# A change to a kernel

A Trainium2 kernel in Tile. Each change is traced through the code before it is run; then its result is given, and at the end why.

## The inputs

The reference program's inputs, by name, type and shape:

~~~text
L0_attn_x: float32 [4, 1024, 256]
L0_attn_W_state: float32 [256, 256]
L0_attn_b_state: float32 [256]
L0_attn_W_gate: float32 [256, 256]
L0_attn_b_gate: float32 [256]
L0_ffn_n1_w: float32 [256]
L0_ffn_n2_w: float32 [256]
L0_ffn_wq: float32 [256, 256]
L0_ffn_wk: float32 [256, 256]
L0_ffn_wv: float32 [256, 256]
L0_ffn_wo: float32 [256, 256]
L0_ffn_qn_w: float32 [16]
L0_ffn_kn_w: float32 [16]
L0_ffn_gate_w: float32 [4, 256]
L0_ffn_e0_up: float32 [512, 256]
L0_ffn_e0_down: float32 [256, 512]
L0_ffn_e1_w1: float32 [512, 256]
L0_ffn_e1_w2: float32 [512, 256]
L0_ffn_e1_down: float32 [256, 512]
L0_ffn_e2_l1: float32 [512, 256]
L0_ffn_e2_l2: float32 [512, 512]
L0_ffn_e2_l3: float32 [512, 512]
L0_ffn_e2_l4: float32 [256, 512]
L0_ffn_e3_down: float32 [256, 256]
L0_ffn_e3_up: float32 [512, 256]
L0_ffn_e3_out: float32 [256, 512]
~~~

## The kernel

This version passes the check below. Parts that the changes do not touch are left out, as marked.

~~~python
from contextlib import ExitStack
import concourse.bass as bass
import concourse.tile as tile
from concourse import mybir
from concourse.masks import make_identity
from concourse._compat import with_exitstack
F32 = mybir.dt.float32
U32 = mybir.dt.uint32
I32 = mybir.dt.int32
BF16 = mybir.dt.bfloat16
AF = mybir.ActivationFunctionType
ALU = mybir.AluOpType
AX = mybir.AxisListType
PSUM = bass.MemoryType.PSUM
DRAM = bass.MemoryType.DRAM
P = 128
B, T, C = 4, 1024, 256
NCC = C // P
NI = T // P
H, HD = 16, 16
NHC = 4
NT = B * NI
M = 64
CO = C - M
E = 4
HID = 512
NHID = HID // P
# ... lines 28 to 33 stand in the diff
FMAX = 3.4028234663852886e38
NEG = -3.0e38
@with_exitstack
def kernel_body(
    ctx: ExitStack,
    tc: tile.TileContext,
    x: bass.AP,
    w_sg: bass.AP,
    vecs: bass.AP,
    w_qk: bass.AP,
    w_v: bass.AP,
    w_o: bass.AP,
    w_gate: bass.AP,
    e0_up: bass.AP,
    e0_down: bass.AP,
    e1_w1: bass.AP,
    e1_w2: bass.AP,
    e1_down: bass.AP,
    e2_l1: bass.AP,
    e2_l2: bass.AP,
    e2_l3: bass.AP,
    e2_l4: bass.AP,
    e3_down: bass.AP,
    e3_up: bass.AP,
    e3_out: bass.AP,
    out: bass.AP,
):
    nc = tc.nc
    const = ctx.enter_context(tc.tile_pool(name="const", bufs=1))
    dram = ctx.enter_context(tc.tile_pool(name="dram", bufs=1, space=DRAM))
    row_d = dram.tile([TOKENS + 1, ROW], F32, name="row_d")
    ident = const.tile([P, P], F32, name="ident")
    make_identity(nc, ident)
    mhalf = const.tile([P, 2 * H], F32, name="mhalf")
    nc.gpsimd.memset(mhalf, -0.5)
    vec = const.tile([P, 10], F32, name="vec")
# ... lines 70 to 73 left out
    hb_g = const.tile([P, NCC], F32, name="hb_g")
    nc.vector.tensor_scalar_mul(hb_g, vec[:, 6:8], 0.5)
    route = dict(
        ids=const.tile([P, LISTS], U32, name="ids"),
        counts=const.tile([1, KINDS], I32, name="counts"),
    )
    keys = const.tile([P, B, NHC * T], F32, name="keys")
    values = const.tile([P, B, NI * H * (HD + 1)], F32, name="values")
    weights, e_weights = {}, []
    for arena, group in (
        (keys[:, 0], dict(u0=e0_up, d0=e0_down, u1=e1_w1, v1=e1_w2)),
        (values[:, 0], dict(u3=e3_up)),
        (keys[:, 1], dict(l1=e2_l1, l2=e2_l2, d1=e1_down)),
        (keys[:, 2], dict(b3=e3_down, l3=e2_l3, l4=e2_l4, d3=e3_out)),
    ):
        at, loads = 0, []
        for name, ap in group.items():
            k, n = ap.shape[0] // P, ap.shape[1]
            weights[name] = arena[:, at : at + k * n].rearrange("p (k n) -> p k n", k=k)
            loads.append((weights[name], ap, name in ("u0", "u1", "v1", "l1", "b3")))
# ... lines 94 to 105 stand in the diff
    def __init__(self):
        self.at = float("inf")
class Slots:
    def __init__(self, tiles):
        self.tiles = tiles
        self.free = [0.0] * len(tiles)
    def best(self):
        n = min(range(len(self.free)), key=lambda n: self.free[n])
        return n, self.free[n]
class Banks:
    def __init__(self, pairs, single):
        self.pairs, self.one = pairs, single
        self.free = [0.0] * 7
    def pick(self, n_pairs):
        if n_pairs:
            order = sorted(range(3), key=lambda p: self.when([2 * p, 2 * p + 1]))
            return [[2 * p, 2 * p + 1] for p in order[:n_pairs]]
        return [[min((6, 5, 4), key=lambda b: (self.free[b], -b))]]
    def when(self, banks):
        return max(self.free[b] for b in banks)
    def tile(self, banks):
        if len(banks) == 2:
            return self.pairs[banks[0] // 2]
        b = banks[0]
        return self.one if b == 6 else self.pairs[b // 2][:, b % 2, :]
class Op:
    def __init__(self, eng, cost, prio, reads=(), slots=(), pairs=None, lag=0.0, either=(), ahead=0.0):
        self.eng, self.cost, self.prio, self.reads = eng, cost, prio, reads
        self.slots, self.pairs, self.lag, self.either = slots, pairs, lag, either
        self.ahead = ahead
class Plan:
    HOP = 0.03
    def __init__(self, banks):
        self.banks = banks
        self.clock = dict.fromkeys(("PE", "ACT", "DVE", "POOL", "SP"), 0.0)
        self.end = 0.0
        self.events = {}
    def ev(self, *key):
        return self.events.setdefault(key, Ready())
# ... lines 145 to 156 left out
    def done(self, *key):
        self.ev(*key).at = self.end
    def give(self, *what):
        for w in what:
            if isinstance(w[0], Slots):
                w[0].free[w[1]] = self.end + self.HOP
            else:
                for b in w:
                    self.banks.free[b] = self.end + self.HOP
    def run(self, streams):
        waiting = {}
        for n, s in enumerate(streams):
            op = next(s, None)
            if op is not None:
                waiting[n] = op
        while waiting:
            best = None
            for n, op in waiting.items():
                t = self.start(op)
                key = (t - op.ahead, op.prio, n)
                if best is None or key < best[0]:
                    best = (key, n, op, t)
            _, n, op, t = best
            assert t < float("inf"), "streams wait for each other"
            got = []
            for s in op.slots:
                k, _ = s.best()
                s.free[k] = float("inf")
                got.append((s, k))
            if op.pairs is not None:
                for banks in self.banks.pick(op.pairs):
                    for b in banks:
                        self.banks.free[b] = float("inf")
                    got.append(banks)
            self.clock[op.eng] = t + op.cost
            self.end = t + op.cost + op.lag
            try:
                waiting[n] = streams[n].send(got)
# ... lines 195 to 203 stand in the diff
    ctx.enter_context(tc.manual_schedule())
    wp = ctx.enter_context(tc.tile_pool(name="wp", bufs=1))
# ... lines 206 to 237 stand in the diff
    mask = wp.tile([P, P], BF16, name="mask")
    low = wp.tile([P, E, E], F32, name="low")
    nlow = wp.tile([P, E, E], F32, name="nlow")
    earlier = wp.tile([P, P], F32, name="earlier")
    every = wp.tile([P, P], F32, name="every")
    base = wp.tile([P, KINDS], F32, name="base")
    first = wp.tile([P, KINDS], F32, name="first")
    number = wp.tile([P, NI, B], F32, name="number")
    ramp = wp.tile([P, LISTS], F32, name="ramp")
    listed = wp.tile([P, LISTS], F32, name="listed")
    kT = keys.rearrange("p b (h t) -> p b h t", h=NHC)
# ... lines 249 to 255 stand in the diff
        nc.vector.tensor_copy(ident_h, ident)
        nc.vector.memset(av, 0.0)
        nc.vector.memset(qn_s, 1.0)
        for s in range(4):
# ... lines 260 to 270 stand in the diff
            nc.vector.memset(p, 0.0)
            nc.vector.memset(p[:, 1, :, HD : HD + 1], 1.0)
        for cc in range(NCC):
            yield Op("DVE", 1.1, 50.0)
            nc.vector.tensor_scalar_mul(wqk[:, cc, :], wqk[:, cc, :], n1_w[:, cc : cc + 1])
            nc.vector.tensor_scalar_mul(wv[:, cc, :], wv[:, cc, :], n1_w[:, cc : cc + 1])
            nc.vector.tensor_scalar_mul(wg[:, cc, :], wg[:, cc, :], n2_w[:, cc : cc + 1])
        for h in range(0, H, 4):
            yield Op("DVE", 1.2, 50.0)
            for b in range(B):
                nc.vector.memset(v_all[:, b, :, h : h + 4, HD : HD + 1], 1.0)
        nc.vector.memset(low, 0.0)
# ... lines 283 to 286 left out
        yield Op("POOL", 1.5, -1.0)
        nc.gpsimd.memset(mask, 0.0)
        nc.gpsimd.affine_select(
            out=mask, in_=mask, pattern=[[-1, P]],
            compare_op=ALU.is_ge, fill=NEG, base=0, channel_multiplier=1,
        )
        nc.gpsimd.memset(earlier, 1.0)
        nc.gpsimd.affine_select(
            out=earlier, in_=earlier, pattern=[[1, P]],
            compare_op=ALU.is_gt, fill=0.0, base=0, channel_multiplier=-1,
        )
        nc.gpsimd.memset(every, 1.0)
        for k in range(KINDS):
            nc.gpsimd.memset(first[:, k : k + 1], float(k * TOKENS))
        nc.gpsimd.tensor_copy(base, first)
        nc.gpsimd.iota(
            number, pattern=[[-P, NI], [-T, B]], base=TOKENS, channel_multiplier=-1,
            allow_small_or_imprecise_dtypes=True,
        )
        nc.gpsimd.iota(
            ramp, pattern=[[1, LISTS]], base=0, channel_multiplier=0,
# ... lines 308 to 351 left out
    def inputs():
        for i in range(NI):
            xc, = yield Op("SP", 0.1, 0.0, slots=[xcs], lag=3.5)
# ... lines 355 to 359 left out
    def projections():
        for i in range(NI):
# ... lines 362 to 388 left out
            parts = [(0, 0), (0, 1), (1, 0), (1, 1)]
# ... lines 390 to 422 left out
    def recurrence():
        prev = None
        for i in range(NI):
            while i not in st_of:
                yield Op("POOL", 0.0, -9.0, [ev("st", i)])
            st = sts.tiles[st_of[i][1]]
# ... lines 429 to 447 left out
    def before():
        for i in range(NI):
# ... lines 450 to 458 left out
            st, g = sts.tiles[st_of[i][1]], gs.tiles[g_of[i][1]]
# ... lines 460 to 527 left out
            for b in range(B):
                tok = slice(b * P, (b + 1) * P)
                rb = r3[:, b : b + 1]
                pad, pb = yield Op(
# ... lines 532 to 574 left out
            for b in range(B):
                yield Op("DVE", 0.8, prio + b)
                pad = pads.tiles[pad_of[i, b][1]]
# ... lines 578 to 590 left out
                nc.scalar.activation(
                    kT[:, b, :, i * P : (i + 1) * P],
                    banks.tile(pb).rearrange("p (h q) -> p h q", q=P),
# ... lines 594 to 602 left out
    def heads_T(prio, pad, side, reads, want=()):
        *got, pb = yield Op("PE", 0.6, prio, reads, want, pairs=0, lag=0.2)
        flat = pad.rearrange("p s h d -> p s (h d)")
        for hc in range(NHC):
            nc.tensor.transpose(
                banks.tile(pb)[:, hc * P : (hc + 1) * P],
# ... lines 609 to 611 left out
    def queries(prio, q, pb, reads):
        yield Op("ACT", 0.69, prio, reads)
        nc.scalar.activation(
            q[0].tiles[q[1]], banks.tile(pb).rearrange("p (h q) -> p h q", q=P),
# ... lines 616 to 621 left out
    tiles = [(i, b) for i in range(NI) for b in range(B)]
# ... lines 623 to 629 left out
    def scores():
# ... lines 631 to 638 left out
        def weigh(step, p, pb):
            n, i, b, hc, g, k0, k1, at = step
# ... lines 641 to 652 left out
        def look(step, p, pb):
            n, i, b, hc, g, k0, k1, at = step
# ... lines 655 to 666 left out
        while na < len(mine) or nl < len(next_):
# ... lines 668 to 672 left out
            if not todo:
                waits = [ev("q2", *mine[na][0][1:3])] if na < len(mine) else []
                if nl < len(next_):
                    waits.append(ev("q1", *next_[nl][0][1:3]))
# ... lines 677 to 686 left out
            at = min(step[7] - 1.05 * (kind == "s") for kind, step, _ in todo)
# ... lines 688 to 691 left out
            parts = [
# ... lines 693 to 701 left out
            for (kind, step, p), pb in zip(todo, pbs):
                n, i, b, hc, g, k0, k1, at = step
                if kind == "s" and k1 > i:
                    o = (i - k0) * P
                    for j in range(2):
                        nc.tensor.matmul(
                            banks.tile(pb)[:, j, o : o + P], lhsT=ident_h, rhs=mask,
# ... lines 709 to 721 left out
    def look_maxima():
        for n, i, b, hc, g, k0, k1, at in steps:
# ... lines 724 to 727 left out
            for p in (1, 0):
# ... lines 729 to 731 left out
                nc.vector.tensor_reduce(
                    nm[:, g, h : h + 2], banks.tile(pb)[:, :, :w], AX.X, ALU.max, negate=True
                )
                give(pb)
            if (hc, k1) == (NHC - 1, i + 1):
                yield Op("DVE", 0.18, at - 1.05)
                pad = pads.tiles[pad_of[i, b][1]]
# ... lines 739 to 744 left out
    def look_queries():
        for n, (i, b) in enumerate(tiles):
            while (i, b) not in pad_of:
                yield Op("PE", 0.0, n - 0.9, [ev("max", i, b)])
            pad = pads.tiles[pad_of[i, b][1]]
            q, pb = yield from heads_T(n - 0.9, pad, 0, [ev("max", i, b)], [q2s])
            give(pad_of[i, b])
            done("pq2", i, b)
            yield from queries(n - 0.9, q, pb, [ev("pq2", i, b)])
            q2_of[i, b] = q
            done("q2", i, b)
    def exps():
        for n, i, b, hc, g, k0, k1, at in steps:
            key = (i, b, hc, g)
            of_step["ex", key] = []
            for p in range(2):
                ex, = yield Op(
                    "ACT", 0.2 + 1.67e-3 * (k1 - k0) * P, at, [ev("sT", key, p)], [exs]
                )
                e = exs.tiles[ex[1]]
                w = (k1 - k0) * P
                pb = of_step["sT", key, p]
                nc.scalar.activation(
                    e.rearrange("p j k q -> p j (k q)")[:, :, :w],
                    banks.tile(pb)[:, :, :w], AF.Exp,
                )
                give(pb)
                done("e", key, p)
                of_step["ex", key].append(ex)
    def masks():
        for n, i, b, hc, g, k0, k1, at in steps:
            key = (i, b, hc, g)
            for p in range(2):
                if k1 > i:
                    yield Op("POOL", 0.42, at, [ev("e", key, p)])
                    e = exs.tiles[of_step["ex", key][p][1]]
                    d = e[:, :, i - k0, :]
                    nc.gpsimd.affine_select(
                        out=d, in_=d, pattern=[[0, 2], [1, P]],
                        compare_op=ALU.is_ge, fill=0.0, base=0, channel_multiplier=-1,
                    )
                    done("ex", key, p)
    def sums():
        for n, i, b, hc, g, k0, k1, at in steps:
            key = (i, b, hc, g)
            which = "ex" if k1 > i else "e"
            reads = [ev(which, key, 0), ev(which, key, 1), ev("v", i)]
            if (hc, g) == (0, 0) and n:
                reads.append(ev("av free", n - 1))
            yield Op("PE", 0.24 * (k1 - k0) + 0.2, at - 0.3, reads, lag=0.2)
            ex = of_step["ex", key]
            for kb in range(k0, k1):
                for j in range(4):
                    nc.tensor.matmul(
                        av[32 * j : 32 * j + HD + 1, hc, :],
                        lhsT=v_all[:, b, kb, 4 * hc + j, :],
                        rhs=exs.tiles[ex[j // 2][1]][:, j % 2, kb - k0, :],
                        start=(kb == 0), stop=(kb == i),
                    )
# ... lines 804 to 811 stand in the diff
            done("av free", n)
            row, pb = yield Op(
                "PE", 0.6, prio, [ev("av free", n)], [rows], pairs=0, lag=0.2
            )
            pa = banks.tile(pb)
            for hc in range(NHC):
                nc.tensor.transpose(pa[:, hc * P : (hc + 1) * P], avT[:, hc, :], ident)
            done("pa", n)
            yield Op("DVE", 0.7, prio, [ev("pa", n)])
            pa = pa.rearrange("p (h d) -> p h d", d=32)
            rs = stat.tile([P, H, 1], F32, tag="rs", name="rs")
            nc.vector.reciprocal(rs, pa[:, :, HD : HD + 1])
            ao = rows.tiles[row[1]]
            nc.vector.tensor_tensor(
                ao.rearrange("p (h d) -> p h d", d=HD), pa[:, :, 0:HD],
                rs.to_broadcast([P, H, HD]), ALU.mult,
# ... lines 828 to 830 left out
            to, pb = yield Op("PE", 0.4, prio, [ev("ao", n)], [tees], pairs=0, lag=0.2)
            pt = banks.tile(pb)[:, : NCC * P].rearrange("p (k t) -> p k t", t=P)
            for cc in range(NCC):
                nc.tensor.transpose(pt[:, cc, :], ao[:, cc * P : (cc + 1) * P], ident)
# ... lines 835 to 838 left out
            nc.scalar.copy(aoT, pt)
            give(pb)
            done("aoT", n)
            pb, = yield Op("PE", 0.8, prio, [ev("aoT", n)], pairs=0, lag=0.2)
            po = banks.tile(pb)[:, :CO]
            for cc in range(NCC):
                nc.tensor.matmul(
                    po, lhsT=aoT[:, cc, :], rhs=wo[:, cc, :],
                    start=(cc == 0), stop=(cc == NCC - 1),
                )
            give(to)
            done("po", n)
            yield Op("DVE", 0.36, prio, [ev("po", n)])
            xn = xns.tiles[xn_of[i][1]]
# ... lines 853 to 860 stand in the diff
            for b in range(B):
                row, = yield Op("ACT", 0.6, prio, [ev("x2", i, b)], [rows])
                xn = xns.tiles[xn_of[i][1]]
                nc.scalar.activation(
                    rows.tiles[row[1]], xn[:, b, :], AF.Square, accum_out=ss[:, b : b + 1]
                )
                give(row)
            done("ss2", i)
            x2 = [ev("x2", i, b) for b in range(B)]
            yield Op("SP", 0.1, prio, x2, lag=3.0)
            nc.sync.dma_start(of_chunk(i, 0, C), xn)
            yield Op("POOL", 1.1, prio, [ev("ss2", i)])
            wr = stat.tile([P, B, E + 1], F32, tag="wr", name="wr", bufs=1)
            z4 = stat.tile([P, B], F32, tag="z4", name="z4")
            nc.gpsimd.tensor_scalar(z4, ss, 1.0 / C, RMS_EPS, ALU.mult, ALU.add)
# ... lines 876 to 882 left out
            nc.scalar.copy(xfT, psum_t)
            give(pt)
            done("xfT", i)
            pb, = yield Op("PE", 1.0, prio, [ev("xfT", i)], pairs=0, lag=0.2)
            pl = banks.tile(pb)[:, : B * E].rearrange("p (b e) -> p b e", e=E)
            for b in range(B):
                for cc in range(NCC):
                    nc.tensor.matmul(
                        pl[:, b, :], lhsT=xfT[:, cc, b * P : (b + 1) * P], rhs=wg[:, cc, :],
                        start=(cc == 0), stop=(cc == NCC - 1),
# ... lines 893 to 895 left out
            yield Op("DVE", 1.5, prio, [ev("pl", i), ev("r4", i)])
# ... lines 897 to 912 left out
            pr = sm("pr")
# ... lines 914 to 918 left out
            kind = sm("kind", (P, B, KINDS))
            at = 0
# ... lines 921 to 945 left out
            nc.vector.tensor_tensor(kind, kind, cs[:, 0], ALU.mult)
            place = sm("place", (P, B))
            nc.vector.tensor_reduce(place, kind, AX.X, ALU.add)
            whole = stat.tile([P, 3, B], I32, tag="whole", name="whole")
# ... lines 950 to 958 left out
            for b in range(B):
                row, tee = yield Op("DVE", 0.5, prio, [ev("places", i)], [rows, tees])
                of_ = rows.tiles[row[1]][:, :LISTS]
# ... lines 962 to 965 left out
                nc.vector.tensor_scalar(
                    of_, ramp, part[:, 1, b : b + 1], number[:, i, b : b + 1],
                    ALU.is_equal, ALU.mult,
                )
                done("hot", i, b)
                got = yield Op(
                    "PE", 0.4, prio, [ev("hot", i, b)], pairs=None if pb else 0, lag=0.2
                )
                if got:
                    pb, = got
                nc.tensor.matmul(
                    banks.tile(pb)[:, :LISTS], lhsT=hot, rhs=of_,
                    start=(b == 0), stop=(b == B - 1),
                )
                give(row, tee)
            done("lists", i)
# ... lines 982 to 992 stand in the diff
            for w, ap, _ in group:
                nc.sync.dma_start(w, ap.rearrange("(k p) n -> p k n", p=P))
            done("ew", n)
            for w, _, first_ in group:
                for cc in range(NCC if first_ else 0):
                    yield Op("DVE", 0.45, 45.0, [ev("ew", n)])
                    nc.vector.tensor_scalar_mul(w[:, cc, :], w[:, cc, :], n2_w[:, cc : cc + 1])
    def of_chunk(i, c0, c1):
        rows_ = row_d[:TOKENS].rearrange("(b t) c -> t b c", b=B)
        return rows_[i * P : (i + 1) * P, :, c0:c1]
    def gate(pr, w, sm):
        tot = sm("tot", (P, B, 1))
        nc.vector.tensor_reduce(tot, pr, AX.X, ALU.add)
        nc.vector.reciprocal(tot, tot)
        nc.vector.tensor_tensor(pr, pr, tot.to_broadcast([P, B, E]), ALU.mult)
        gt, ge = sm("gt", (P, B, E, E)), sm("ge", (P, B, E, E))
        full = [P, B, E, E]
        of_j = pr.unsqueeze(2).to_broadcast(full)
        of_i = pr.unsqueeze(3).to_broadcast(full)
# ... lines 1012 to 1014 left out
        over_b = lambda t: t.rearrange("p i j -> p (i j)").unsqueeze(1).to_broadcast(
            [P, B, E * E]
        )
        nc.vector.tensor_tensor(flat(gt), flat(gt), over_b(nlow), ALU.mult)
        nc.vector.tensor_tensor(flat(ge), flat(ge), over_b(low), ALU.mult)
        nc.vector.tensor_tensor(gt, gt, ge, ALU.add)
        mine = sm("mine")
        nc.vector.tensor_reduce(mine, gt, AX.X, ALU.add)
        nc.vector.tensor_scalar(mine, mine, 1.5, None, ALU.is_lt)
        nc.vector.tensor_tensor(w, mine, pr, ALU.mult)
        nc.vector.tensor_reduce(tot, w, AX.X, ALU.add)
        nc.vector.tensor_scalar(tot, tot, 1e-8, None, ALU.add)
        nc.vector.reciprocal(tot, tot)
        nc.vector.tensor_tensor(w, w, tot.to_broadcast([P, B, E]), ALU.mult)
        nc.vector.tensor_scalar(w[:, :, 1:2], w[:, :, 1:2], 0.5, None, ALU.mult)
# ... lines 1030 to 1099 stand in the diff
                tb, = got
            nc.vector.tensor_scalar(
                x[:, t, :], rw[:, t, 0:C], rw[:, t, ROW - 1 : ROW], None, ALU.mult
            )
            done("xs", c, g, t)
        yield Op("PE", 0.6, 5.0, [ev("xs", c, g, t) for t in range(NT2)], lag=0.2)
        for cc in range(NCC):
            for t in range(NT2):
                nc.tensor.transpose(
                    tbanks.tiles[tb[1]][:, cc, t * P : (t + 1) * P], x[:, t, cc * P : (cc + 1) * P], ident
# ... lines 1110 to 1122 stand in the diff
            nk = w.shape[1]
            for j in range(nk):
                nc.tensor.matmul(
                    hb[0].tiles[hb[1]], lhsT=w[:, j, m * P : (m + 1) * P], rhs=src[:, j, :],
                    start=(j == 0), stop=(j == nk - 1),
                )
        def products(e, prio):
            src, held = xT, None
            reads = [ev("xT", c, g)]
            for n, (how, name) in enumerate(layers[e]):
                w = weights[name]
                nk = w.shape[1]
                if how == "down":
                    for t in range(NT2):
                        got = yield Op(
                            "PE", 0.34 * nk, prio, reads, [] if t else [ob_], lag=0.2
                        )
                        if got:
                            ob, = got
                        for j in range(nk):
                            nc.tensor.matmul(
                                ob[0].tiles[ob[1]][:, t, :],
# ... lines 1145 to 1147 left out
                    made["o", e] = ob
                    done("o", me, e)
# ... lines 1150 to 1152 left out
                for m in range(w.shape[2] // P):
                    for part in ("u1", "v1") if how == "pair" else (name,):
                        *got, hb = yield Op(
                            "PE", 0.45 * nk + 0.03, prio, reads, [hb_] if to else [hid_, hb_],
                            lag=0.2,
                        )
                        if got:
                            to = got[0]
                            made["hid", e, n] = to
                        product(weights[part], m, src, hb)
                        made["h", e, n, m, part] = hb
                        done("h", me, e, n, m, part)
                if held:
                    give(held)
                held, src = to, to[0].tiles[to[1]]
                reads = [ev("hid", me, e, n, m) for m in range(w.shape[2] // P)]
        def activations(e, prio):
            for n, (how, name) in enumerate(layers[e]):
                if how == "down":
                    break
                for m in range(weights[name].shape[2] // P):
                    key = ("h", e, n, m, name)
                    while key not in made:
                        yield Op("ACT", 0.0, prio, [ev("h", me, e, n, m, name)])
                    src = hb_.tiles[made[key][1]]
# ... lines 1178 to 1184 stand in the diff
                        continue
                    t_, = yield Op("ACT", 0.4, prio, [ev("h", me, e, n, m, name)], [t_s])
                    t = t_s.tiles[t_[1]]
                    nc.scalar.activation(t, src, AF.Tanh, scale=0.5)
                    done("t", me, m)
                    yield Op("DVE", 0.45, prio, [ev("t", me, m)])
                    nc.vector.scalar_tensor_tensor(t, t, 1.0, src, ALU.add, ALU.mult)
                    give(made[key])
                    key = ("h", e, n, m, "v1")
                    while key not in made:
                        yield Op("DVE", 0.0, prio, [ev("h", me, e, n, m, "v1")])
                    yield Op("DVE", 0.45, prio, [ev("h", me, e, n, m, "v1")])
                    nc.vector.tensor_tensor(to, hb_.tiles[made[key][1]], t, ALU.mult)
                    give(made[key], t_)
                    done("hid", me, e, n, m)
        def outputs(e, prio):
            while ("o", e) not in made:
                yield Op("DVE", 0.0, prio, [ev("o", me, e)])
            ob = made["o", e]
            for t in range(NT2):
                yield Op("DVE", 0.42, prio, [ev("o", me, e)])
                y = rw[:, t, M:C]
                nc.vector.scalar_tensor_tensor(
                    y, ob[0].tiles[ob[1]][:, t, :], rw[:, t, 2 * C + e : 2 * C + e + 1], y,
                    ALU.mult, ALU.add,
                )
                done("y", me, e, t)
            give(ob)
        def last():
            mv = stat.tile([P, NT2, 2], F32, tag="mv5", name="mv5")
            for t in range(NT2):
                yield Op("DVE", 0.6, 3.0, [ev("y", me, e, t) for e in pairs[c]])
                st6 = stat.tile([P, 6], F32, tag="st6", name="st6")
                nc.vector.bn_stats(st6, rw[:, t, 0:C])
                nc.vector.bn_aggr(mv[:, t, :], st6)
            done("mv", me)
            yield Op("POOL", 1.1, 3.0, [ev("mv", me)])
            z = stat.tile([P, NT2], F32, tag="z5", name="z5")
            r = stat.tile([P, NT2], F32, tag="r5", name="r5")
            nc.gpsimd.tensor_scalar(z, mv[:, :, 1], LN_EPS, None, ALU.add)
            nc.gpsimd.tensor_tensor(r, z, mhalf[:, :NT2], ALU.pow)
            done("r", me)
            for t in range(NT2):
                yield Op("DVE", 0.85, 3.0, [ev("r", me)])
                y = rw[:, t, 0:C]
                nc.vector.tensor_scalar(
                    y, y, mv[:, t, 0:1], r[:, t : t + 1], ALU.subtract, ALU.mult
# ... lines 1232 to 1271 stand in the diff
    import concourse.bacc as bacc
    from concourse.bass_utils import run_bass_kernel_spmd
    a = {k: np.asarray(v) for k, v in inputs.items()}
    ffn = {k[len("L0_ffn_") :]: v for k, v in a.items() if k.startswith("L0_ffn_")}
    att = {k[len("L0_attn_") :]: v for k, v in a.items() if k.startswith("L0_attn_")}
    def per_channel(v):
        return v.reshape(NCC, P).T
    def per_slot(v):
        slots = np.zeros((4, 32), np.float32)
        slots[:, :HD] = v
        slots[:, HD] = 1.0
        return slots.reshape(P, 1)
    vecs = np.concatenate(
# ... lines 1285 to 1287 left out
        axis=1,
    )
    sent = {
        "x": att["x"],
        "w_sg": np.concatenate([att["W_state"].T, att["W_gate"].T], axis=1),
        "vecs": vecs,
        "w_qk": np.concatenate([ffn["wq"].T, ffn["wk"].T], axis=1),
        "w_v": ffn["wv"].T,
        "w_o": ffn["wo"].T[:, M:],
        "w_gate": ffn["gate_w"].T,
# ... lines 1298 to 1312 left out
    for name, v in sent.items():
        arrays[f"in_{name}"] = np.ascontiguousarray(v)
        args.append(
            nc.dram_tensor(f"in_{name}", v.shape, F32, kind="ExternalInput").ap()
        )
    args.append(nc.dram_tensor("out_0", (B, T, C), F32, kind="ExternalOutput").ap())
# ... lines 1319 to 1322 left out
~~~

## The check

Each version is built for the chip and then run in the instruction-level simulator with its race detector on. The run must end, and the outputs must be finite and agree with the reference within bounds. A version can fail by a data race, a semaphore race, a deadlock, NaN or inf, wrong values, a read of memory that it has not written, or a refusal by the build. The simulator fills memory that was never written with NaN and refuses most reads of bytes that still belong to an earlier tile. Tile gives a tile its slot at its first write; tiles of one tag take their slots in the order in which the code first writes them, while other ready work may be reordered; a deadlock over slots is found when the kernel is built.

## Change 1, to the kernel above

~~~diff
--- before.py
+++ after.py
@@ -28,6 +28,7 @@
 TOKENS = B * T
 KINDS = E * (E - 1) // 2
 LISTS = KINDS * TOKENS // P
+EARLY = 3
 ROW = 2 * C + E + 1
 LN_EPS = 1e-5
 RMS_EPS = 1.1920929e-07
@@ -94,12 +95,13 @@
             at += k * n
         e_weights.append(loads)
     e_weights = [e_weights[0] + e_weights[1], *e_weights[2:]]
-    first_half(
+    route["early"] = const.tile([P, 2], U32, name="early")
+    route["early_rows"] = values[:, 1, : 2 * ROW].rearrange("p (k n) -> p k n", k=2)
+    sandwich(
         tc, ident, mhalf, hb_g, route, keys, values,
-        x, w_sg, w_qk, w_v, w_o, w_gate, row_d, e_weights,
+        x, w_sg, w_qk, w_v, w_o, w_gate, row_d, weights, e_weights, out,
         n1_w, n2_w, b_s, qn_w, kn_w,
     )
-    second_half(tc, ident, mhalf, route, weights, row_d, out)
 AHEAD = 0.7
 AHEAD_OF_OTHERS = 0.3
 class Ready:
@@ -195,9 +197,9 @@
             except StopIteration:
                 del waiting[n]
 @with_exitstack
-def first_half(
+def sandwich(
     ctx, tc, ident, mhalf, hb_g, route, keys, values,
-    x, w_sg, w_qk, w_v, w_o, w_gate, row_d, e_weights,
+    x, w_sg, w_qk, w_v, w_o, w_gate, row_d, weights, e_weights, out,
     n1_w, n2_w, b_s, qn_w, kn_w,
 ):
     nc = tc.nc
@@ -206,32 +208,34 @@
     sp = ctx.enter_context(tc.tile_pool(name="sp", bufs=2))
     stat = ctx.enter_context(tc.tile_pool(name="st1", bufs=2))
     psum = ctx.enter_context(tc.tile_pool(name="psum", bufs=1, space=PSUM))
+    inner = ctx.enter_context(ExitStack())
+    ip = inner.enter_context(tc.tile_pool(name="ip", bufs=1))
     banks = Banks(
         [psum.tile([P, 2, 512], F32, name=f"pair{n}") for n in range(3)],
         psum.tile([P, 512], F32, name="one"),
     )
     plan = Plan(banks)
     ev, done, give = plan.ev, plan.done, plan.give
-    def slots(n, shape, name):
-        return Slots([wp.tile(shape, F32, name=f"{name}{k}") for k in range(n)])
-    def load(ap, shape, name):
-        t = wp.tile(shape, F32, name=name)
+    def slots(n, shape, name, pool=wp):
+        return Slots([pool.tile(shape, F32, name=f"{name}{k}") for k in range(n)])
+    def load(ap, shape, name, pool=wp):
+        t = pool.tile(shape, F32, name=name)
         nc.scalar.dma_start(t, ap.rearrange("(k p) n -> p k n", p=P))
         return t
-    xcs = slots(1, [P, B, C], "xc")
     big = slots(2, [P, NCC, 4 * P], "big")
-    sts = slots(2, [P, NCC * B, P], "st")
-    gs = slots(2, [P, NCC * B, P], "g")
     xns = slots(2, [P, B, C], "xn")
-    pads = slots(5, [P, 2, H, 32], "pad")
-    q1s = slots(2, [P, NHC, P], "q1")
-    q2s = slots(2, [P, NHC, P], "q2")
-    exs = slots(4, [P, 2, 4, P], "ex")
     rows = slots(3, [P, C], "row")
     tees = slots(2, [P, NCC, P], "tee")
-    wsg = load(w_sg, [P, NCC, 2 * C], "wsg")
-    wqk = load(w_qk, [P, NCC, 2 * C], "wqk")
-    wv = load(w_v, [P, NCC, C], "wv")
+    xcs = slots(1, [P, B, C], "xc", ip)
+    sts = slots(2, [P, NCC * B, P], "st", ip)
+    gs = slots(2, [P, NCC * B, P], "g", ip)
+    wsg = load(w_sg, [P, NCC, 2 * C], "wsg", ip)
+    wqk = load(w_qk, [P, NCC, 2 * C], "wqk", ip)
+    wv = load(w_v, [P, NCC, C], "wv", ip)
+    pads = slots(5, [P, 2, H, 32], "pad", ip)
+    q1s = slots(2, [P, NHC, P], "q1", ip)
+    q2s = slots(2, [P, NHC, P], "q2", ip)
+    exs = slots(4, [P, 2, 4, P], "ex", ip)
     wo = load(w_o, [P, NCC, CO], "wo")
     wg = load(w_gate, [P, NCC, E], "wg")
     ident_h = wp.tile([P, P], BF16, name="ident_h")
@@ -249,7 +253,7 @@
     v_all = values.rearrange("p b (i h d) -> p b i h d", i=NI, h=H)
     av = psum.tile([P, NHC, P], F32, name="av")
     avT = wp.tile([P, NHC, P], F32, name="avT")
-    sq = wp.tile([P, 2 * H, HD], F32, name="sq")
+    sq = ip.tile([P, 2 * H, HD], F32, name="sq")
     qn_s = wp.tile([P, 1], F32, name="qn_s")
     def once():
         yield Op("DVE", 2.0, 50.0)
@@ -260,11 +264,17 @@
             sl = slice(32 * s, 32 * s + HD)
             nc.vector.tensor_scalar_mul(qn_s[sl], qn_w[sl], HD ** -0.5)
         nc.vector.memset(listed, 0.0)
-        nothing = wp.tile([1, ROW // 11], F32, name="nothing")
+        nothing = sq.rearrange("p h d -> p (h d)")[:, :C]
         nc.vector.memset(nothing, 0.0)
+        some = nothing.unsqueeze(1)
+        for c0, c1 in ((0, C), (2 * C, ROW)):
+            nc.sync.dma_start(
+                of_chunk(NI - 1, c0, c1), some[:, :, : c1 - c0].to_broadcast([P, B, c1 - c0])
+            )
         for k in range(11):
             nc.sync.dma_start(
-                row_d[TOKENS : TOKENS + 1, k * ROW // 11 : (k + 1) * ROW // 11], nothing
+                row_d[TOKENS : TOKENS + 1, k * ROW // 11 : (k + 1) * ROW // 11],
+                nothing[0:1, : ROW // 11],
             )
         for p in pads.tiles:
             yield Op("DVE", 1.2, 50.0)
@@ -804,8 +814,9 @@
             give(*ex)
             if (hc, k1) == (NHC - 1, i + 1):
                 done("av", n)
-    def after():
-        for n, (i, b) in enumerate(tiles):
+    def after(ns):
+        for n in ns:
+            i, b = tiles[n]
             prio = n + 1.5
             yield Op("DVE", 0.69, n - 0.5, [ev("av", n)])
             nc.vector.tensor_copy(avT, av)
@@ -853,8 +864,8 @@
             nc.vector.tensor_tensor(xn[:, b, M:], po, xn[:, b, M:], ALU.add)
             give(pb)
             done("x2", i, b)
-    def experts_input():
-        for i in range(NI):
+    def experts_input(chunks):
+        for i in chunks:
             prio = 4.0 * i + 9.0
             xn = None
             ss = stat.tile([P, B], F32, tag="ss2", name="ss2")
@@ -982,11 +993,35 @@
             yield Op("DVE", 0.4, prio, [ev("lists", i)])
             nc.vector.tensor_tensor(listed, listed, banks.tile(pb)[:, :LISTS], ALU.add)
             give(pb)
+            if i == NI - 2:
+                at = EARLY * TOKENS // P
+                yield Op("DVE", 0.6, prio)
+                ids = route["early"]
+                of_group = stat.tile([P, 2], F32, tag="og", name="og", bufs=1)
+                nc.vector.tensor_scalar(
+                    of_group, listed[:, at : at + 2], -1.0, float(TOKENS), ALU.mult, ALU.add
+                )
+                nc.vector.tensor_copy(ids, of_group)
+                b_ = base[:, EARLY : EARLY + 1]
+                nc.vector.tensor_scalar(b_, b_, float(EARLY * TOKENS + 2 * P), None, ALU.max)
+                done("early")
             if i == NI - 1:
+                yield Op("DVE", 1.1, prio)
                 nc.vector.tensor_scalar(listed, listed, -1.0, float(TOKENS), ALU.mult, ALU.add)
                 nc.vector.tensor_copy(route["ids"], listed)
                 nc.vector.tensor_tensor(base, base, first, ALU.subtract)
                 nc.vector.tensor_copy(route["counts"], base[0:1])
+                done("ids")
+    def early_rows():
+        for t in range(2):
+            yield Op("POOL", 1.25, 60.0, [ev("early"), ev("av", NT - B + 1)], lag=3.0)
+            nc.gpsimd.indirect_dma_start(
+                out=route["early_rows"][:, t, :], out_offset=None, in_=row_d[:, :],
+                in_offset=bass.IndirectOffsetOnAxis(
+                    ap=route["early"][:, t : t + 1], axis=0
+                ),
+            )
+            done("rows", EARLY, 0, t)
     def expert_weights():
         for n, group in enumerate(e_weights):
             yield Op("SP", 0.1, 40.0 + n, [ev("av", NT - B + n)], lag=8.0)
@@ -1030,70 +1065,97 @@
         return mine
     plan.run([
         inputs(), projections(), once(), recurrence(), before(), scores(), look_maxima(),
-        look_queries(), exps(), masks(), sums(), after(), experts_input(),
-        expert_weights(),
+        look_queries(), exps(), masks(), sums(), after(range(NT - 1)),
+        experts_input(range(NI - 1)), expert_weights(), early_rows(),
     ])
+    inner.close()
+    experts(
+        tc, plan, banks, av, ident, mhalf, route, weights, keys, values, row_d, out,
+        [after([NT - 1]), experts_input([NI - 1])],
+    )
 @with_exitstack
-def second_half(ctx, tc, ident, mhalf, route, weights, row_d, out):
+def experts(
+    ctx, tc, plan, banks, av, ident, mhalf, route, weights, keys, values, row_d, out, gates
+):
     nc = tc.nc
-    ctx.enter_context(tc.manual_schedule())
-    wp = ctx.enter_context(tc.tile_pool(name="ewp", bufs=1))
+    wp = ctx.enter_context(tc.tile_pool(name="ewp", bufs=1, reuse_waits="tile"))
     stat = ctx.enter_context(tc.tile_pool(name="est", bufs=2))
-    psum = ctx.enter_context(tc.tile_pool(name="eps", bufs=1, space=PSUM))
     NT2 = 2
     N = NT2 * P
-    plan = Plan(None)
     ev, done, give = plan.ev, plan.done, plan.give
     out_rows = out.rearrange("b t c -> (b t) c")
     ids = route["ids"]
-    def slots(n, shape, name, pool=wp):
-        return {
-            what: Slots([pool.tile(shape, F32, name=f"{name}{what}{k}") for k in range(n[what])])
-            for what in n
-        }
-    both = lambda n: {"first": n, "next": n}
-    rows = slots({"first": 3, "second": 3, "next": 3}, [P, NT2, ROW], "rw")
-    xs = slots(both(1), [P, NT2, C], "xs")
-    xTs = slots(both(2), [P, NCC, N], "xT")
-    hids = slots(both(3), [P, NHID, N], "hid")
-    ts = slots(both(2), [P, N], "t")
-    hbanks = slots({"first": 2, "next": 3}, [P, N], "hb", psum)
-    obanks = slots(both(1), [P, NT2, CO], "ob", psum)
-    tbanks = slots({"any": 1}, [P, NCC, N], "tb", psum)["any"]
+    def slots(n, shape, name):
+        return Slots([wp.tile(shape, F32, name=f"{name}{k}") for k in range(n)])
+    def parts(arena, at, n, shape):
+        size = shape[0] * shape[1]
+        return [
+            arena[:, at + k * size : at + (k + 1) * size].rearrange(
+                "p (a b) -> p a b", a=shape[0]
+            )
+            for k in range(n)
+        ]
+    both = ("first", "next")
+    hids = {
+        "first": slots(3, [P, NHID, N], "hid"),
+        "next": Slots(parts(keys[:, B - 1], 0, 3, (NHID, N))),
+    }
+    rows = {w: slots(3, [P, NT2, ROW], "rw" + w).tiles for w in ("first", "second", "next")}
+    xTs = {
+        "first": parts(values[:, 2], 0, 2, (NCC, N)), "next": parts(values[:, 2], 1024, 2, (NCC, N)),
+    }
+    xs = {
+        "first": parts(values[:, 1], NT2 * ROW, 1, (NT2, C)),
+        "next": parts(values[:, 3], 0, 1, (NT2, C)),
+    }
+    ts = {w: slots(2, [P, N], "t" + w) for w in both}
+    single = [banks.tile([b]) for b in range(7)] + [av.rearrange("p h q -> p (h q)")]
+    halves = lambda b, n: single[b][:, : 2 * n].rearrange("p (k n) -> p k n", k=2)
+    hbanks = {
+        "first": Slots([single[b][:, :N] for b in (0, 1)]),
+        "next": Slots([single[b][:, :N] for b in (4, 5, 6)]),
+    }
+    obanks = {"first": Slots([halves(2, CO)]), "next": Slots([halves(7, CO)])}
+    tbanks = Slots([halves(3, N)])
+    banks.free[0:4] = [float("inf")] * 4
     pairs = [(a, b) for a in range(E) for b in range(a + 1, E)]
-    n_of = [
-        nc.values_load(
-            route["counts"][0:1, k : k + 1], min_val=0, max_val=TOKENS,
-            skip_runtime_bounds_check_because="a count of tokens; it is only compared",
-        )
-        for k in range(KINDS)
-    ]
     layers = [
         [("up", "u0"), ("down", "d0")],
         [("pair", "u1"), ("down", "d1")],
         [("up", "l1"), ("up", "l2"), ("up", "l3"), ("down", "l4")],
         [("up", "b3"), ("up", "u3"), ("down", "d3")],
     ]
+    order = [EARLY] + [c for c in range(KINDS) if c != EARLY]
+    turn_of = {c: n for n, c in enumerate(order)}
+    def kind(n):
+        return order[n] if n < KINDS else None
     def of(c, g):
-        return ("first", c % 2) if g == 0 else ("next", g % 2)
+        return ("first", turn_of[c] % 2) if g == 0 else ("next", g % 2)
     def rows_of(c, g):
-        what, k = ("first", c) if g == 0 else ("second", c) if g == 1 else ("next", g)
-        return rows[what].tiles[k % 3]
-    def fetch(c, g):
-        if c >= KINDS or g * N >= TOKENS:
+        if (c, g) == (EARLY, 0):
+            return route["early_rows"]
+        n = turn_of[c]
+        what, k = ("first", n) if g == 0 else ("second", n) if g == 1 else ("next", g)
+        return rows[what][k % 3]
+    def ids_of(c, g, t):
+        if (c, g) == (EARLY, 0):
+            return route["early"][:, t : t + 1]
+        at = (c * TOKENS + g * N) // P + t
+        return ids[:, at : at + 1]
+    def fetch(c, g, at=0.0):
+        if c is None or g * N >= TOKENS:
             return
         rw = rows_of(c, g)
         for t in range(NT2):
-            at = (c * TOKENS + g * N) // P + t
-            yield Op("POOL", 1.25, 0.0, lag=3.0)
+            yield Op("POOL", 1.25, at, [ev("ids")], lag=3.0)
             nc.gpsimd.indirect_dma_start(
                 out=rw[:, t, :], out_offset=None, in_=row_d[:, :],
-                in_offset=bass.IndirectOffsetOnAxis(ap=ids[:, at : at + 1], axis=0),
+                in_offset=bass.IndirectOffsetOnAxis(ap=ids_of(c, g, t), axis=0),
             )
             done("rows", c, g, t)
     def turn(c, g):
         what, k = of(c, g)
-        rw, x = rows_of(c, g), xs[what].tiles[0]
+        rw, x = rows_of(c, g), xs[what][0]
         for t in range(NT2):
             got = yield Op("DVE", 0.36, 3.0, [ev("rows", c, g, t)], [] if t else [tbanks])
             if got:
@@ -1110,13 +1172,13 @@
                 )
         done("xT0", c, g)
         yield Op("ACT", 0.62, 0.5, [ev("xT0", c, g)])
-        nc.scalar.copy(xTs[what].tiles[k], tbanks.tiles[tb[1]])
+        nc.scalar.copy(xTs[what][k], tbanks.tiles[tb[1]])
         give(tb)
         done("xT", c, g)
     def group(c, g, then):
         what, k = of(c, g)
         me = (c, g)
-        xT, rw = xTs[what].tiles[k], rows_of(c, g)
+        xT, rw = xTs[what][k], rows_of(c, g)
         hid_, t_s, hb_, ob_ = hids[what], ts[what], hbanks[what], obanks[what]
         made = {}
         def product(w, m, src, hb):
@@ -1178,7 +1240,7 @@
                     hid = made["hid", e, n]
                     to = hid_.tiles[hid[1]][:, m, :]
                     if how == "up":
-                        yield Op("ACT", 0.4, prio, [ev("h", me, e, n, m, name)])
+                        yield Op("ACT", 0.4, prio, [ev("h", me, e, n, m, name), ev("pr", NI - 1)])
                         nc.scalar.activation(to, src, AF.Gelu)
                         give(made[key])
                         done("hid", me, e, n, m)
@@ -1232,40 +1294,55 @@
                 )
                 nc.vector.tensor_tensor(y, y, rw[:, t, C : 2 * C], ALU.add)
                 done("z", me, t)
-                at = (c * TOKENS + g * N) // P + t
                 yield Op("POOL", 1.2, 3.0, [ev("z", me, t)], lag=3.0)
                 nc.gpsimd.indirect_dma_start(
                     out=out_rows,
-                    out_offset=bass.IndirectOffsetOnAxis(ap=ids[:, at : at + 1], axis=0),
+                    out_offset=bass.IndirectOffsetOnAxis(ap=ids_of(c, g, t), axis=0),
                     in_=y, in_offset=None, bounds_check=TOKENS - 1, oob_is_err=False,
                 )
         ea, eb = sorted(pairs[c], key=lambda e: -len(layers[e]))
+        if (c, g) == (EARLY, 0):
+            ea, eb = 1, ea + eb - 1
         plan.run([
             *then, products(ea, 1.0), products(eb, 2.0), activations(ea, 1.0),
             activations(eb, 2.0), outputs(ea, 1.0), outputs(eb, 2.0), last(),
         ])
     def groups(c, g):
+        n = turn_of[c]
         more = (g + 1) * N < TOKENS
         label = f"kind{c}group{g + 1}"
-        if more:
+        if more and n_of:
             tc.mark_branch_hint_location(
                 label, n_of[c] > (g + 1) * N, engines=[mybir.EngineType.PE]
             )
         then = [fetch(c, g + 2)]
         if g == 0:
-            then += [fetch(c + 2, 0), fetch(c + 2, 1)]
-            if c + 1 < KINDS:
-                then.append(turn(c + 1, 0))
+            then += [fetch(kind(n + 2), 0), fetch(kind(n + 2), 1)]
+            if n + 1 < KINDS:
+                then.append(turn(kind(n + 1), 0))
         if more:
             then.append(turn(c, g + 1))
+        if (c, g) == (EARLY, 0):
+            then = [
+                *gates, turn(c, 0), fetch(c, 1, 0.0), fetch(kind(1), 0, 1.0), fetch(c, 2, 2.0),
+                fetch(kind(1), 1, 3.0), fetch(kind(2), 0, 4.0), fetch(kind(2), 1, 5.0),
+                turn(c, 1), turn(kind(1), 0),
+            ]
         group(c, g, then)
+        if not n_of:
+            n_of.extend(
+                nc.values_load_multi_w_load_instructions(
+                    route["counts"][0:1, :], min_val=0, max_val=TOKENS,
+                    skip_runtime_bounds_check_because="counts of tokens, only compared",
+                )[1]
+            )
         if more:
             with tc.If(
                 n_of[c] > (g + 1) * N, preferred_fallthrough_block=True, label=label
             ):
                 groups(c, g + 1)
-    plan.run([fetch(0, 0), fetch(0, 1), fetch(1, 0), fetch(1, 1), turn(0, 0)])
-    for c in range(KINDS):
+    n_of = []
+    for c in order:
         groups(c, 0)
 def kernel(**inputs):
     import numpy as np
~~~

### Trace

1. The hunks, in order.
- `EARLY = 3`; const tile `early` [P, 2] U32; `early_rows` is `values[:, 1, :1034]`.
- `first_half` becomes `sandwich`, which ends by calling `experts`.
- New pool `ip` holds xc, st, g, wsg, wqk, wv, pad, q1, q2, ex and sq. `slots` and `load` gain a pool argument.
- `nothing` becomes a view of `sq`. Zeros go to chunk 7 of `row_d`, columns 0:256 and 512:517.
- `after(ns)` and `experts_input(chunks)` take ranges.
- At i=6 the early list is frozen and `base` is raised. `done("ids")` at i=7. New stream `early_rows`.
- `inner.close()`, then expert tiles in `ewp`, in `keys[:, 3]`, in `values[:, 1..3]` and in banks 0-7 of the old PSUM tiles.
- Kind order 3,0,1,2,4,5; Gelu waits on `ev("pr", 7)`; registers are loaded after the first group.

2. Zero row. `sq` has 32*16 = 512 floats per partition, so `[:, :C]` gives [128, 256]. `some` is [128, 1, 256]; broadcast to [128, 4, 256] it matches `of_chunk(7, 0, 256)`, and the other piece is [128, 4, 5]. ROW = 517 = 11*47, so `nothing[0:1, :47]` matches the padding row. Could `before` have live data in `sq` when the memset lands? This block has only the yield `Op("DVE", 2.0, 50.0)` and can start at time 0, while the inputs have lag 3.5. It is emitted first, and the later `sq` writes are ordered after the DMA reads as ordinary dependencies.

3. Early list. `number` is TOKENS minus the token, so `listed * -1 + TOKENS` gives the token, or 4096 where nothing is listed. 4096 is the zero row, and `bounds_check=TOKENS - 1` drops it in the scatter. Column `at` = 3*4096/128 = 96, and columns 96:98 hold the first 256 places. Could chunk 7 still add to them? `b_` becomes max(b_, 12288+256), so every later kind-3 place is at least 256 into its list. With 100 tokens after seven chunks, places 100..255 stay padding. The count becomes 256 plus the new tokens, at most 768 in that case. With more than 256 the max changes nothing. If chunk 7 adds none, the count is exactly 256 and `n_of[3] > 256` is false; if it adds some, group 1 runs. No token is lost or doubled. Operand types are plain fp32 on Vector, then a cast to U32.

4. Early gather. It waits for `ev("early")` and `ev("av", 29)`. Tile 29 is (7, 1), the last reader of `values[:, 1]`, so the overwrite is emitted after its last read. Its ids name only tokens of chunks 0..6 or the padding row, so chunk 7's final gate values are not needed. Columns 0:C and 2C:ROW of chunk 7 have zeros. The write of columns C:2C is in lines left out, as is the gate-column write. The real chunk-7 writes of columns 0:C and 2C:ROW come later in emitted order and are ordered against the gather through the dram tile.

5. Split streams. `sums` at n=31 needs `ev("av free", 30)`; `after(range(31))` covers n=0..30. `after([31])` reads `av`, avT, rows, tees, xns, wo; `experts_input([7])` shows rows, tees, xns, wg, stat. None of the printed names is in `ip`. `big` stays in `wp`. All scores and exps end in the first run, so closing `ip` strands no printed reader.

6. Space. `ip` in bytes: 4096+8192+8192+4096+4096+2048+20480+4096+4096+16384+2048 = 77824. `ewp`: hids 3*4096 = 12288, rows 9*4136 = 37224, ts 4*1024 = 4096, in all 53608, plus small `est` tiles. This fits under the freed region. In the first phase only `early` and `og` are new, while the 188-byte `nothing` row goes.

7. Arena views. `keys[:, 3]` has 4096 floats and the hids use 3072. `values[:, b]` has 8*16*17 = 2176: early rows take 0..1034, xs first 1034..1546; xT views in b=2 end at 2048; xs next ends at 512. Weights occupy `keys[:, 0..2]` and `values[:, 0]`. Nothing overlaps, and keys and values of attention are dead by the second run.

8. PSUM. hb uses banks 0,1; ob bank 2 (2*192 = 384 floats); tb bank 3 (512 floats); next uses 4,5,6 and av's bank. Could the gate streams take a bank that the group holds? `banks.free[0:4] = inf` leaves 6,5,4 for singles and pair 2 for a pair. The `xfT` transpose needs 1024 floats, one pair, and pair 2 can serve it; its Op line is left out. Group (3, 0) uses only "first" banks, so 4..7 belong to the gates. In ob, t=0 finishes its accumulation before t=1 starts: `start` clears bits of the bank, as the Trainium skill's PSUM page says, and leaves the finished data.

9. Shared xs. `turn(3, 0)` and `turn(0, 0)` now run in one plan and both write `xs["first"][0]`. Could the second overwrite before the first's transposes are emitted? The first op of a turn takes the sole `tbanks` slot before writing `x`, and returns it only at `give(tb)` after the ACT copy. The turns exclude each other. Their xT slots are 0 and 1; `turn(3, 1)` uses next slot 1.

10. Plan deadlock in group (3, 0). `pairs[3]` = (1, 2), sorted to ea=2, eb=1, then `ea, eb = 1, 2`. Expert 1 holds one hid, expert 2 at most two: three slots. Gelu of expert 2 may hold a hb bank until `pr` of chunk 7; the gates need no hb, hid or t slot, so they advance. Expert 1's Tanh path needs no `pr` and frees its bank before v1 must have one. The printed `done` for `pr` lies in left-out lines, so it cannot be quoted. Fetches wait on `ids`, which the gates deliver.

11. Row buffers. n=0 prefetches second[0], next[2], first[1], second[1], first[2], second[2]. n=1 fetches first[0] and second[0] for n=3; second[0]'s user (3, 1) was emitted before. n=2 fetches first[1] for n=4 after n=1 has finished. Each (c, g) with g>=2 uses next[g%3], prefetched two groups earlier. Each row is used with the same ids for gather and scatter.

12. Control. `n_of` is empty only for the first group, which skips the hint; counts are then loaded at top level, after chunk 7 wrote them, and before the first `If`. Some `ewp` tiles (ts next, rows next[0] and next[1]) are first written inside an `If`, in space reused from `ip`. Their waits are Tile's own; what `reuse_waits="tile"` does with a branch not taken is not printed. No printed line shows a missing wait.

13. Weighing. No step reached a fault. The riskiest new access is the early gather into attention's value arena before the last chunk is routed. `ev("av", NT - B + 1)` closes the overwrite, and the `ALU.max` on `base` closes the list. What remains uncertain is pool reuse across branches and the left-out writes. The forecast is that the version passes.

Verdict before the run: it passes the check (chance of passing: 77 in 100).

### Result

The version passed the check.

## Why change 1 passed

A near version was refused by the build:

~~~text
ValueError: Not enough space for pool "ip" with 76.1875 kb per partition, max_allocated=0 in MemoryType.SB. There was 76.15625 kb per partition left
  Pool allocated at kernel.py:212
  line 1391, in kernel: kernel_body(tc, *args)
~~~

From that version to this one:

~~~diff
--- before.py
+++ after.py
@@ -265,9 +265,15 @@
             nc.vector.tensor_scalar_mul(qn_s[sl], qn_w[sl], HD ** -0.5)
         nc.vector.memset(listed, 0.0)
-        nothing = ip.tile([1, ROW // 11], F32, name="nothing")
+        nothing = sq.rearrange("p h d -> p (h d)")[:, :C]
         nc.vector.memset(nothing, 0.0)
+        some = nothing.unsqueeze(1)
+        for c0, c1 in ((0, C), (2 * C, ROW)):
+            nc.sync.dma_start(
+                of_chunk(NI - 1, c0, c1), some[:, :, : c1 - c0].to_broadcast([P, B, c1 - c0])
+            )
         for k in range(11):
             nc.sync.dma_start(
-                row_d[TOKENS : TOKENS + 1, k * ROW // 11 : (k + 1) * ROW // 11], nothing
+                row_d[TOKENS : TOKENS + 1, k * ROW // 11 : (k + 1) * ROW // 11],
+                nothing[0:1, : ROW // 11],
             )
         for p in pads.tiles:
~~~

The tightest place is space. The near version asked for 76.1875 kb in `ip` with 76.15625 kb left: 78016 bytes against 77984, so 32 too many. The printed `ip` tiles, `sq` included, sum to 77824 bytes. The difference of 192 is the 188-byte `nothing` row padded to a multiple of 32. `nothing = sq.rearrange("p h d -> p (h d)")[:, :C]` takes no tile of its own, which leaves 160 bytes. The rule, that a pool must fit in what is left, comes from the message.

The same lines also send zeros to chunk 7. The early gather reads `in_=row_d[:, :]` after `ev("early")` and `ev("av", NT - B + 1)`, before the second run routes chunk 7. The zeros sent to `of_chunk(NI - 1, c0, c1)` for columns 0:256 and 512:517 give those bytes a writer. The near version lacks them, but its build stopped first, and the early ids name only tokens of chunks 0..6 or the padding row. The writer of columns 256:512 is not printed.

The list itself is held by `ALU.max` with `float(EARLY * TOKENS + 2 * P)`: chunk 7 can add kind-3 places only from 256 on, after columns 96:98 were frozen. Event 29 is tile (7, 1), the last reader of `values[:, 1]`, so the gathered rows overwrite nothing still needed.

On a chip. No chip run of this version is shown, and a pass in the simulator leaves that open.

The trace in hindsight. Steps 3 and 4 carried the forecast: the frozen list, the event for tile 29 and the zeros for chunk 7. Step 6 summed `ip` correctly at 77824 bytes and noted that "the 188-byte `nothing` row goes", but set no limit beside it. The message supplies one: 77984 bytes, so the removed row decided the build. Step 13 named the early gather as the riskiest access, which misses this margin of 160 bytes.

Steps 4, 8 and 10 leaned partly on left-out lines: the remaining `row_d` writes, the `xfT` Op and the `done` for `pr`. Step 12 left open what `reuse_waits="tile"` does across branches. The pass settles these doubts for the build and the simulated run; a branch that the test inputs did not take stays not run.

To carry over. When tiles move into a nearly full pool, add up the pool with each tile padded to 32 bytes, small rows included. When a gather over a whole DRAM tensor is moved ahead of its last writer, check that every column of each row that its ids can name already has a writer.
